# A change to a kernel

A Trainium2 kernel in raw Bass. Each change is traced through the code before it is run; then its result is given, and at the end why.

## The inputs

From the reference program:

~~~python
kernel_name = 'mk_seq_preln_d1_jaxref_r8_791fb4'
_drawn_inputs = setup_inputs
def setup_inputs(seed: int=0):
    np.random.seed(seed)
    _w = jnp.asarray
    def _L0_attn_setup():
        import jax, jax.numpy as jnp
        import numpy as np
        EMBED_DIM = 128
        NUM_HEADS = 16
        HEAD_DIM = EMBED_DIM // NUM_HEADS
        key = jax.random.key(seed)
        kx, kq, kk, kv, ko = jax.random.split(key, 5)
        scale = 1.0 / np.sqrt(EMBED_DIM)
        return {'x': jax.random.normal(kx, (4, 256, EMBED_DIM), dtype=jnp.float32), 'w_q': jax.random.normal(kq, (EMBED_DIM, EMBED_DIM), dtype=jnp.float32) * scale, 'w_k': jax.random.normal(kk, (EMBED_DIM, EMBED_DIM), dtype=jnp.float32) * scale, 'w_v': jax.random.normal(kv, (EMBED_DIM, EMBED_DIM), dtype=jnp.float32) * scale, 'w_o': jax.random.normal(ko, (EMBED_DIM, EMBED_DIM), dtype=jnp.float32) * scale}
    _L0_attn_in = _L0_attn_setup()
    def _L0_ffn_setup():
        import jax, jax.numpy as jnp
        import numpy as np
        B, S, D, E, F, K = (4, 128, 128, 8, 352, 1)
        key = jax.random.key(seed)
        ks = jax.random.split(key, 8)
        sc = 0.02
        return {'x_bsD': jax.random.normal(ks[0], (B, S, D), jnp.float32), 'router_DE': jax.random.normal(ks[1], (D, E), jnp.float32) * sc, 'w1_eDF': jax.random.normal(ks[2], (E, D, F), jnp.float32) * sc, 'w3_eDF': jax.random.normal(ks[3], (E, D, F), jnp.float32) * sc, 'w2_eFD': jax.random.normal(ks[4], (E, F, D), jnp.float32) * sc, 'ws1_DF': jax.random.normal(ks[5], (D, F), jnp.float32) * sc, 'ws3_DF': jax.random.normal(ks[6], (D, F), jnp.float32) * sc, 'ws2_FD': jax.random.normal(ks[7], (F, D), jnp.float32) * sc}
    _L0_ffn_in = _L0_ffn_setup()
    _d = {'L0_attn_x': _L0_attn_in['x'], 'L0_attn_w_q': _L0_attn_in['w_q'], 'L0_attn_w_k': _L0_attn_in['w_k'], 'L0_attn_w_v': _L0_attn_in['w_v'], 'L0_attn_w_o': _L0_attn_in['w_o'], 'L0_ffn_router_DE': _L0_ffn_in['router_DE'], 'L0_ffn_w1_eDF': _L0_ffn_in['w1_eDF'], 'L0_ffn_w3_eDF': _L0_ffn_in['w3_eDF'], 'L0_ffn_w2_eFD': _L0_ffn_in['w2_eFD'], 'L0_ffn_ws1_DF': _L0_ffn_in['ws1_DF'], 'L0_ffn_ws3_DF': _L0_ffn_in['ws3_DF'], 'L0_ffn_ws2_FD': _L0_ffn_in['ws2_FD']}
    _x0 = _d['L0_attn_x']
    _d['L0_attn_x'] = jax.random.normal(jax.random.fold_in(jax.random.key(seed), 1), (4, 1024, 128), dtype=_x0.dtype)
    del _x0
    return _d
def setup_inputs(seed=0):
    import zlib
    import numpy as np
    out = dict(_drawn_inputs(seed))
    spreads = {}
    factors = {'L0_ffn_router_DE': 8.0,
     'L0_ffn_w1_eDF': 8.0,
     'L0_ffn_w3_eDF': 8.0,
     'L0_ffn_w2_eFD': 8.0,
     'L0_ffn_ws1_DF': 5.869,
     'L0_ffn_ws3_DF': 5.863,
     'L0_ffn_ws2_FD': 5.865}
    for name, (base, spread) in spreads.items():
        noise = np.random.default_rng([zlib.crc32(name.encode()), seed]).standard_normal(out[name].shape)
        drawn = base * np.exp(spread * noise) if base else spread * noise
        out[name] = jnp.asarray(drawn.astype(out[name].dtype))
    for name, factor in factors.items():
        out[name] = (out[name] * factor).astype(out[name].dtype)
    return out
~~~

## The kernel

This version passes the check below. Parts that the changes do not touch are left out, as marked.

~~~python
import struct
from contextlib import ExitStack
import concourse.bass as bass
from concourse import mybir
F32 = mybir.dt.float32
BF16 = mybir.dt.bfloat16
ALU = mybir.AluOpType
ACT = mybir.ActivationFunctionType
AX = mybir.AxisListType
P = 128
B, S, D = 4, 1024, 128
H, DH = 16, 8
TB = S // P
T = B * TB
CH = 512
NCH = B * S // CH
CT = CH // P
C0 = S // CH
HG = 4
NG = H // HG
ROWS = 3 * 3 * DH
MROW = 96
STEPS = (S // CH) * TB
AHEAD = 4
UNITS = HG * TB
LEAD = 4
OWN_ORDER = (("T", 0), ("S", 0), ("T", 1), ("T", 2), ("S", 1), ("T", 3))
BORROWED_ORDER = (("T", 0), ("T", 1), ("T", 2), ("S", 0), ("T", 3), ("S", 1))
TWO_ONES = struct.unpack("<f", b"\x80\x3f\x80\x3f")[0]
EPS = 1e-5
E_BITS = 3
E, F = 8, 352
FC = 3
NT = T + E - 1
SHARED_FIRST = 18
ROUTED_BASE = SHARED_FIRST
LAG = 5
SHARED_BASE = SHARED_FIRST + NT
def preln_attention_moe_kernel(nc, x_in, w_q, w_k, w_v, w_o, router, w1, w3, w2, ws1, ws3, ws2, out):
    x_tiles = x_in.rearrange("b (t p) d -> p (b t) d", p=P)
    out_tiles = out.rearrange("b (t p) d -> p (b t) d", p=P)
    q_parts = nc.dram_tensor("q_parts", (H, 3 * DH, B * S), BF16, kind="Internal").ap()
    k_parts = nc.dram_tensor("k_parts", (H, 5 * DH, B * S), BF16, kind="Internal").ap()
    x_sorted = nc.dram_tensor("x_sorted", (NT * P, D), F32, kind="Internal").ap()
    y_sorted = nc.dram_tensor("y_sorted", (NT * P, D), F32, kind="Internal").ap()
    with ExitStack() as ctx:
        def sb(name, shape, dt):
            return ctx.enter_context(nc.sbuf_tensor(name, shape, dt))
        def sem(name):
            return ctx.enter_context(nc.semaphore(name))
        x_sb = sb("x_sb", [P, T, D], F32)
# ... lines 52 to 55 left out
        attn = sb("attn", [P, T, D], F32)
# ... lines 57 to 60 left out
        ident = sb("ident", [P, P], F32)
        w_raw = sb("w_raw", [P, 4, P], F32)
        w_T = sb("w_T", [P, 4, P], F32)
# ... lines 64 to 67 left out
        stats = sb("stats", [P, T, 6], F32)
        mv = sb("mv", [P, T, 2], F32)
        var_eps = sb("var_eps", [P, T], F32)
        std = sb("std", [P, T], F32)
        rstd = sb("rstd", [P, T], F32)
        shift = sb("shift", [P, T], F32)
        newton = sb("newton", [P, T], F32)
        neg_max = sb("neg_max", [P, 2, UNITS], F32)
        max_parts = sb("max_parts", [UNITS, 3, P], BF16)
        max_T = sb("max_T", [UNITS, P], F32)
        out_T = sb("out_T", [P, CH], F32)
        rden = sb("rden", [P, 4, HG], F32)
        attnT = sb("attnT", [P, 2, P], F32)
        w13 = sb("w13", [P, (E + 1) * 2 * F], F32)
        w2_sb = xn[:].rearrange("p t d -> p (t d)")[:, 0:(E + 1) * FC * D]
        router_sb = sb("router_sb", [P, E], F32)
        x2n = v_tok
        x2nT = q_aug[:].rearrange("p a h s -> p (a h s)").bitcast(F32)[:, 0:T * P]
        gated = attn
# ... lines 87 to 89 left out
        def piece(start, shape):
            n = 2 * shape
            return ffn[:, start:start + n].rearrange("p (r n) -> p r n", r=2)
# ... lines 93 to 100 left out
        before = sb("before", [P, P], BF16)
# ... lines 102 to 106 left out
        logits = scratch[:, 0 * T * E:1 * T * E].rearrange("p (t e) -> p t e", t=T)
# ... lines 108 to 127 left out
        ps = ctx.enter_context(nc.psum_tensor("ps", [P, 8, CH], F32))
        ST, ACC = 4, 7
        def st_bank(m):
            return ST + m % 3
        def tr_bank(w):
            return 2 * (w % 2)
# ... lines 134 to 143 left out
        rstd_step = sem("rstd_step")
# ... lines 145 to 163 left out
        max_done = sem("max_done")
# ... lines 165 to 168 left out
        exp_done = sem("exp_done")
# ... lines 170 to 174 left out
        norm_done = sem("norm_done")
        aT_psum = sem("aT_psum")
        aT_ready = sem("aT_ready")
        proj_psum = sem("proj_psum")
        x2_ready = sem("x2_ready")
        stored = sem("stored")
        ffn_w_loaded = sem("ffn_w_loaded")
        w2_clear = sem("w2_clear")
        consts = sem("consts")
        zero_rows = sem("zero_rows")
        stats2_done = sem("stats2_done")
        mv2_done = sem("mv2_done")
        var2_done = sem("var2_done")
        std2_done = sem("std2_done")
        x2n_ready = sem("x2n_ready")
        x2T_psum = sem("x2T_psum")
        x2T_ready = sem("x2T_ready")
        logits_psum = sem("logits_psum")
        route_step = sem("route_step")
        top_ready = sem("top_ready")
# ... lines 195 to 216 left out
        def pipeline(eng, n, position):
            for i in range(4):
                position(i, i)
            turns = (n - 1 - 4) // 2
            with eng.Fori(4, 3 + 2 * turns, 2) as i:
                position(i, 4)
                position(i + 1, 5)
            for i in range(4 + 2 * turns, n + 2):
                position(i, i)
        def load_group(sp, row, g):
            heads = slice(g * HG, (g + 1) * HG)
            tok = bass.ds(row * S, S)
            for c in range(3):
                rows = slice(c * 3 * DH, (c + 1) * 3 * DH)
                sp.dma_start(q_aug[rows, g, :, :],
                             q_parts[heads, :, tok].rearrange("h r t -> r h t")).then_inc(aug_loaded[g], 16)
                sp.dma_start(k_aug[rows, g, :, :],
                             k_parts[heads, c * DH:(c + 3) * DH, tok].rearrange("h r t -> r h t")
                             ).then_inc(aug_loaded[g], 16)
        LOADS = 6 * 16
        MROWS = 3 * 16
        def load_max_rows(sp, g):
            for c in range(3):
                dst = q_aug[MROW + c:MROW + c + 1, g, :, :].rearrange("o h (t q) -> o (h t) q", q=P)
                sp.dma_start(dst, max_parts[:, c, :]
                             ).then_inc(mrow_loaded[g], 16)
        def ring_free(eng, signal, base, i, near):
            if near >= 2:
                eng.wait_ge(signal, base + i - 1)
            elif base:
                eng.wait_ge(signal, base)
        def has(i, n):
            return not isinstance(i, int) or i < n
        @block.sync
        def _(sp):
            def load_x(b):
                sp.dma_start(x_sb[:, b * TB:(b + 1) * TB, :],
                             x_tiles[:, b * TB:(b + 1) * TB, :]).then_inc(x_loaded[b], 16)
            def store_parts(u):
                c, is_k = divmod(u, 2)
                sp.wait_ge(part3_ready, u + 1)
                tok = slice(c * CH, (c + 1) * CH)
                if not is_k:
                    for a in range(3):
                        sp.dma_start(q_parts[:, a * DH:(a + 1) * DH, tok],
                                     parts[:, u % 4, a, :]).then_inc(parts_out[u % 4], 16)
                else:
                    for a in range(5):
                        sp.dma_start(k_parts[:, a * DH:(a + 1) * DH, tok],
                                     parts[:, u % 4, a % 3, :]).then_inc(parts_out[u % 4], 16)
# ... lines 267 to 303 left out
            def batch_row(b, last):
                for g in range(NG):
                    if not (last and g > 0):
                        if g > 0:
                            sp.wait_ge(st_done, (b * NG + g) * HG * STEPS)
                            load_group(sp, b + 1, g - 1)
                        else:
                            sp.wait_ge(st_done, b * NG * HG * STEPS + 1)
                            load_group(sp, b, 3)
                    if not (last and g == NG - 1):
                        sp.wait_ge(max_step, (b * NG + g + 2) * 4)
                        load_max_rows(sp, (g + 1) % NG)
# ... lines 316 to 319 left out
            def load_sorted(i, p):
                sp.dma_start(xs_sb[:, p, :], x_sorted[bass.ds(i * P, P), :]).then_inc(xs_loaded[p], 16)
            def store_y(i, p):
                sp.wait_ge(y_read, ROUTED_BASE + i + 1)
                sp.dma_start(y_sorted[bass.ds(i * P, P), :], y_sb[:, p, :]).then_inc(y_stored[p], 16)
# ... lines 325 to 363 left out
            def made(ins):
                nonlocal n_consts
                n_consts += 1
                ins.then_inc(consts, 1)
                pool.wait_ge(consts, n_consts)
# ... lines 369 to 376 left out
            def copy_v(row, g, slot):
                for j in range(HG):
                    c = (g * HG + j) * DH
                    pool.tensor_copy(v_aug[:, slot, :, j, 0:DH],
                                     v_tok[:, bass.ds(row * TB, TB), c:c + DH]).then_inc(vaug_ready, 1)
# ... lines 382 to 397 left out
            def batch_row(b, last):
                for g in range(NG):
                    if last and g == NG - 1:
                        continue
                    if g > 0:
                        pool.wait_ge(pv_done, (b * NG + g) * STEPS)
                    else:
                        pool.wait_ge(pv_done, b * NG * STEPS + 1)
                    copy_v(b + (g + 1) // NG, (g + 1) % NG, (g + 1) % 2)
# ... lines 407 to 422 left out
        def _(act):
            def root(call, tiles):
                act.wait_ge(var_done, call + 1)
                act.activation(std[:, tiles], var_eps[:, tiles], ACT.Sqrt).then_inc(std_done, 1)
            def keep_v(c, bank):
                act.wait_ge(v_psum, c + 1)
                act.activation(v_tok[:, CT * c:CT * (c + 1), :],
                               ps[:, bank, :].rearrange("p (t e) -> p t e", e=P), ACT.Copy).then_inc(v_ready, 1)
# ... lines 431 to 435 left out
            for c in range(C0):
                for k in range(2):
# ... lines 438 to 440 left out
                    act.wait_ge(resid_ready, u + 1)
                    act.activation(parts[:, u % 4, 1, :], resid[:, u % 2, :], ACT.Copy).then_inc(part2_ready, 1)
                keep_v(c, 4 + c % 2)
            root(1, slice(TB, T))
            def normalise(t):
                act.activation(xn[:, t, :], x_sb[:, t, :], ACT.Identity, bias=shift[:, t:t + 1],
                               scale=rstd[:, t:t + 1]).then_inc(xn_ready, 1)
            act.wait_ge(shift_ready, 1)
            for t in range(CT * C0, CT * (C0 + 1)):
                normalise(t)
            for c in range(C0, NCH):
                act.wait_ge(xT_psum, c + 1)
                act.activation(xnT[:, c * CH:(c + 1) * CH], ps[:, 4, :], ACT.Copy).then_inc(xT_ready, 1)
                if c + 1 < NCH:
                    for t in range(CT * (c + 1), CT * (c + 2)):
                        normalise(t)
                for u in (2 * c, 2 * c + 1):
                    act.wait_ge(part3_ready, 4 if u == 4 else u - 1)
                    act.wait_ge(parts_out[u % 4], 16 * (3, 5)[u % 2] * (u // 4))
                    act.wait_ge(qk_psum, u + 1)
                    act.activation(resid[:, u % 2, :], ps[:, 5 + u % 2, :], ACT.Copy).then_inc(stage_ready, 1)
                    act.wait_ge(stage_ready, u - 2 * C0 + 1)
                    act.activation(parts[:, u % 4, 0, :], resid[:, u % 2, :], ACT.Copy).then_inc(part1_ready, 1)
                keep_v(c, 7)
                for u in (2 * c, 2 * c + 1):
                    act.wait_ge(resid_ready, u + 1)
                    act.activation(parts[:, u % 4, 1, :], resid[:, u % 2, :], ACT.Copy).then_inc(part2_ready, 1)
            for i in range(4):
                act.wait_ge(parts_out[i], 16 * (3, 5)[i % 2] * NCH // 2)
            def batch_row(b, last):
                for n in range(NG * STEPS):
                    for j in range(HG):
                        act.wait_ge(st_done, (b * NG * STEPS + n) * HG + j + 1)
                        if n >= 2 and j == 0:
                            act.wait_ge(pv_done, b * NG * STEPS + n - 1)
                        act.activation(probs[:, n % 2, j, :], ps[:, st_bank(n % STEPS * HG + j), :],
                                       ACT.Exp).then_inc(exp_done, 1)
                        if n % TB == 0 and n > 0 and j == 3:
                            copy_acc(b, n // TB - 1)
                copy_acc(b, NG * STEPS // TB - 1)
            def copy_acc(b, half):
                halves = NG * STEPS // TB
                act.wait_ge(pv_done, b * NG * STEPS + (half + 1) * TB)
                if half >= 2:
                    act.wait_ge(o_psum, b * halves + half - 1)
                act.activation(o_rows[:, half % 2, :], ps[:, ACC, :], ACT.Copy).then_inc(acc_copied, 1)
            with act.Fori(0, B - 1) as b:
                batch_row(b, False)
            batch_row(B - 1, True)
            for t in range(T):
                act.wait_ge(aT_psum, t + 1)
                if t >= 2:
                    act.wait_ge(proj_psum, t - 1)
                act.activation(attnT[:, t % 2, :], ps[:, t % 2, 0:P], ACT.Copy).then_inc(aT_ready, 1)
            act.wait_ge(var2_done, 1)
            act.activation(std[:], var_eps[:], ACT.Sqrt).then_inc(std2_done, 1)
            for c in range(NCH):
                act.wait_ge(x2T_psum, c + 1)
                act.activation(x2nT[:, c * CH:(c + 1) * CH], ps[:, c % 2, :], ACT.Copy).then_inc(x2T_ready, 1)
            act.wait_ge(top_ready, 1)
            act.activation(gate_e[:], top[:], ACT.Exp, scale=-1.0).then_inc(gate_exp, 1)
            def silu(base, i, near):
                act.wait_ge(h_done, base + i + 1)
                ring_free(act, g_ready, base, i, near)
                act.activation(silu_sb[:, near % 2, :], ps[:, near % 2, 0:F], ACT.Silu).then_inc(silu_done, 1)
            def place_shared(base, tile, i, near):
                ring_free(act, h_done, base, i, near)
                act.activation(xT_sb[:, near % 2, :], x2nT[:, bass.ds((tile + i) * P, P)], ACT.Copy
                               ).then_inc(ffn_x_ready, 1)
            def place_routed(i, near):
                act.wait_ge(xsT_psum, i + 1)
                ring_free(act, h_done, ROUTED_BASE, i, near)
                act.activation(xT_sb[:, near % 2, :], ps[:, 4, 0:P], ACT.Copy).then_inc(ffn_x_ready, 1)
            def shared_run(base, tile, n):
                def position(i, near):
                    if near == 0:
                        place_shared(base, tile, 0, 0)
                    if has(i + 1, n):
                        place_shared(base, tile, i + 1, near + 1)
                    if has(i, n):
                        silu(base, i, near)
                return position
            def routed(i, near):
# ... lines 524 to 529 left out
                if near >= 2:
                    p = near % 2
                    act.wait_ge(y_psum, ROUTED_BASE + i - 1)
                    if near >= 4:
                        act.wait_ge(y_stored[p], (i - p - 2) * 8)
                    act.activation(y_sb[:, p, :], ps[:, 7, 0:P], ACT.Copy).then_inc(y_read, 1)
            pipeline(act, SHARED_FIRST, shared_run(0, 0, SHARED_FIRST))
            pipeline(act, NT, routed)
            pipeline(act, T - SHARED_FIRST, shared_run(SHARED_BASE, SHARED_FIRST, T - SHARED_FIRST))
        @block.tensor
        def _(pe):
# ... lines 541 to 545 left out
            def turn_tokens(c, bank):
                pe.wait_ge(xn_ready, CT * (c + 1))
                for i in range(CT):
                    mm = pe.transpose(ps[:, bank, i * P:(i + 1) * P], xn[:, CT * c + i, :], ident[:])
                mm.then_inc(xT_psum, 1)
            def project_qk(c, k, bank):
                pe.wait_ge(xT_ready, c + 1)
                pe.matmul(ps[:, bank, :], w_T[:, k, :], xnT[:, c * CH:(c + 1) * CH],
                          start=True, stop=True).then_inc(qk_psum, 1)
            def project_v(c, bank):
                for t in range(CT * c, CT * (c + 1)):
                    mm = pe.matmul(ps[:, bank, t % CT * P:(t % CT + 1) * P], xnT[:, t * P:(t + 1) * P], w_T[:, 2, :],
                                   start=True, stop=True)
                mm.then_inc(v_psum, 1)
# ... lines 560 to 586 left out
            def score_unit(row, w):
                g, u = divmod(w, UNITS)
                j, t = divmod(u, TB)
                if u == 0:
                    pe.wait_ge(aug_loaded[g % NG], (row + g // NG + 1) * LOADS)
                for half in range(2):
                    mm = pe.matmul(ps[:, tr_bank(w) + half, :], q_aug[0:MROW, g % NG, j, t * P:(t + 1) * P],
                                   k_aug[0:MROW, g % NG, j, half * CH:(half + 1) * CH], start=True, stop=True)
                mm.then_inc(s_done, 1)
            def scores_T(n, j):
                g, s = divmod(n, STEPS)
                half, t = divmod(s, TB)
                pe.matmul(ps[:, st_bank(s * HG + j), :], k_aug[:, g % NG, j, t * P:(t + 1) * P],
                          q_aug[:, g % NG, j, half * CH:(half + 1) * CH], start=True, stop=True
                          ).then_inc(st_done, 1)
            def max_transpose(group, parity, w):
                pe.wait_ge(max_done, (group + 1) * UNITS)
                pe.transpose(ps[0:UNITS, tr_bank(w), 0:P], neg_max[:, parity, :], ident[:]).then_inc(maxT_psum, 1)
            def out_transpose(b, half, w):
                pe.wait_ge(acc_copied, b * 2 * NG + half + 1)
                for i in range(4):
                    mm = pe.transpose(ps[:, tr_bank(w), i * P:(i + 1) * P], o_rows[:, half % 2, i * P:(i + 1) * P],
                                      ident[:])
                mm.then_inc(o_psum, 1)
            for c, stage in preparations[:AHEAD]:
                prepare(c, stage)
            pe.wait_ge(xT_ready, C0)
            pe.wait_ge(resid_ready, 2 * C0)
            for w in range(UNITS + 2 * LEAD):
                if w >= 2:
                    pe.wait_ge(max_done, w - 1)
                score_unit(0, w)
                for c, stage in preparations[AHEAD + w * 2 // 3:AHEAD + (w + 1) * 2 // 3]:
                    prepare(c, stage)
            pe.wait_ge(stage_ready, 2 * (NCH - C0))
            pe.wait_ge(v_ready, NCH)
            pe.wait_ge(max_done, UNITS + 2 * LEAD - 1)
            max_transpose(0, 0, UNITS + 2 * LEAD)
            pe.wait_ge(mrow_loaded[0], MROWS)
            for j in range(HG):
                if j == 3:
                    pe.wait_ge(exp_done, 1)
                scores_T(0, j)
            def values(b, n):
                g, s = divmod(n, STEPS)
                half, t = divmod(s, TB)
                if s == 0:
                    pe.wait_ge(vaug_ready, (b * NG + g + 1) * HG)
                if t == 0 and n > 0:
                    pe.wait_ge(acc_copied, b * 2 * NG + n // TB)
                pe.wait_ge(exp_done, (b * NG * STEPS + n + 1) * HG)
                for j in range(HG):
                    mm = pe.matmul(ps[32 * j:32 * j + 32, ACC, :], v_aug[:, g % 2, t, j, :],
                                   probs[:, n % 2, j, :], start=(t == 0), stop=(t == TB - 1),
                                   tile_position=(0, 32 * j))
                mm.then_inc(pv_done, 1)
            def batch_row(b, last):
                per_row = NG * STEPS
                for n in range(per_row):
                    g, s = divmod(n, STEPS)
                    if n == per_row - 1:
                        values(b, n)
                    borrowed = n == 0 or n > 2 and s in (2, TB + 2) or s == STEPS - LEAD + 1
                    for kind, j in (OWN_ORDER, BORROWED_ORDER)[borrowed]:
                        if kind == "T":
                            if last and n == per_row - 1:
                                continue
                            m = (n + 1) % STEPS * HG + j
                            if m == 0:
                                pe.wait_ge(mrow_loaded[(g + 1) % NG], (b + (g + 1) // NG + 1) * MROWS)
                            used = {0: 1, 1: 4, 2: 4}.get(m, 3)
                            pe.wait_ge(exp_done, (b * per_row + n + 1) * HG + j - used + 1)
                            scores_T(n + 1, j)
                        else:
                            w = UNITS + 2 * LEAD + 2 * n + j
                            if last and w >= NG * UNITS:
                                continue
                            pe.wait_ge(max_done, b * NG * UNITS + w - 1)
                            if j == 0 and s in (2, TB + 2) and n > 2:
                                pe.wait_ge(out_kept, b * 2 * NG + n // TB)
                            if j == 0 and n == 0:
                                pe.wait_ge(max_kept, 1)
                            if j == 0 and s == STEPS - LEAD + 1:
                                pe.wait_ge(max_kept, b * NG + g + 2)
                            score_unit(b, w)
                    if n < per_row - 1:
                        values(b, n)
                    w = UNITS + 2 * LEAD + 2 * (n + 1)
                    if s % TB == 1 and n > 1 or s == STEPS - LEAD and not (last and g == NG - 1):
                        pe.wait_ge(max_done, b * NG * UNITS + min(w - 1, NG * UNITS if last else w))
                        if last and g == NG - 1:
                            pe.wait_ge(out_kept, b * 2 * NG + n // TB - 1)
                    if s == STEPS - LEAD and not (last and g == NG - 1):
                        max_transpose(b * NG + g + 1, (g + 1) % 2, w)
                    if s % TB == 1 and n > 1:
                        out_transpose(b, n // TB - 1, w)
                pe.wait_ge(max_done, b * NG * UNITS + min(w - 1, NG * UNITS if last else w))
                if last:
                    pe.wait_ge(out_kept, b * 2 * NG + 2 * NG - 1)
                out_transpose(b, 2 * NG - 1, w)
                if not last:
                    pe.wait_ge(out_kept, b * 2 * NG + 2 * NG)
                pe.wait_ge(acc_copied, b * 2 * NG + 2 * NG)
            with pe.Fori(0, B - 1) as b:
                batch_row(b, False)
            batch_row(B - 1, True)
            for t in range(T):
                if t == 0:
                    pe.wait_ge(norm_done, B * 2 * NG)
                if t >= 2:
                    pe.wait_ge(aT_ready, t - 1)
                pe.transpose(ps[:, t % 2, 0:P], attn[:, t, :], ident[:]).then_inc(aT_psum, 1)
                pe.wait_ge(aT_ready, t + 1)
                if t >= 2:
                    pe.wait_ge(x2_ready, t - 1)
                pe.matmul(ps[:, 2 + t % 2, 0:P], attnT[:, t % 2, :], w_T[:, 3, :],
                          start=True, stop=True).then_inc(proj_psum, 1)
            for c in range(NCH):
                pe.wait_ge(x2n_ready, 4 * c + 4)
                if c >= 2:
                    pe.wait_ge(x2T_ready, c - 1)
                for i in range(4):
                    mm = pe.transpose(ps[:, c % 2, i * P:(i + 1) * P], x2n[:, 4 * c + i, :], ident[:])
                mm.then_inc(x2T_psum, 1)
                pe.wait_ge(x2T_ready, c + 1)
                if c == 0:
                    pe.wait_ge(ffn_w_loaded, 16 * 11)
                for i in range(4):
                    t = 4 * c + i
                    mm = pe.matmul(ps[:, 4, t * E:(t + 1) * E], x2nT[:, t * P:(t + 1) * P], router_sb[:],
                                   start=True, stop=True)
            mm.then_inc(logits_psum, 1)
            pe.wait_ge(onehot_ready, 1)
            flat = onehot[:].rearrange("p t e -> p (t e)")
            pe.matmul(ps[:, 5, 0:T * E], before[:], flat, start=True, stop=True)
            pe.matmul(ps[:, 6, 0:T * E], ones[:], flat, start=True, stop=True).then_inc(counts_psum, 1)
            pe.wait_ge(rows_ready, 1)
            def hidden(base, i, near, col):
                p = near % 2
                pe.wait_ge(ffn_x_ready, base + i + 1)
                ring_free(pe, g_ready, base, i, near)
                for k in range(2):
                    mm = pe.matmul(ps[:, 2 * k + p, 0:F], xT_sb[:, p, :], w13[:, k * F:][:, bass.ds(col, F)],
                                   start=True, stop=True)
                mm.then_inc(h_done, 1)
            def turn_g(base, i, near):
                p = near % 2
                pe.wait_ge(g_ready, base + i + 1)
                ring_free(pe, gT_ready, base, i, near)
                for c in range(FC):
                    f = min(c * P, F - P)
                    mm = pe.transpose(ps[:, 5 + p, c * P:(c + 1) * P], g_sb[:, p, f:f + P], ident[:])
                mm.then_inc(gT_psum, 1)
            def outputs(base, i, near, col):
                pe.wait_ge(gT_ready, base + i + 1)
                if base or near >= 1:
                    pe.wait_ge(y_read, base + i)
                for c in range(FC):
                    mm = pe.matmul(ps[:, 7, 0:D], gT_sb[:, near % 2, c * P:(c + 1) * P],
                                   w2_sb[:, c * D:][:, bass.ds(col, D)], start=(c == 0), stop=(c == FC - 1))
                mm.then_inc(y_psum, 1)
            def shared_run(base, n):
                def position(i, near):
                    if has(i, n):
                        hidden(base, i, near, E * 2 * F)
                    if near >= 1 and has(i - 1, n):
                        turn_g(base, i - 1, near - 1)
                    if near >= 2:
                        outputs(base, i - 2, near - 2, E * FC * D)
                return position
            def turn_x(i, near):
                pe.wait_ge(xs_loaded[near % 2], x_loads(i, near))
                if near >= 1:
                    pe.wait_ge(ffn_x_ready, ROUTED_BASE + i)
                pe.transpose(ps[:, 4, 0:P], xs_sb[:, near % 2, :], ident[:]).then_inc(xsT_psum, 1)
            def x_loads(i, near):
                return (i - near % 2) * 8 + 16
            def expert_of(i):
                return pe.value_load(tile_expert[0:1, bass.ds(i, 1)], min_val=0, max_val=E - 1)
            def head(i, near, col):
                if near == 0:
                    turn_x(0, 0)
                if has(i + 1, NT):
                    turn_x(i + 1, near + 1)
                if has(i, NT):
                    hidden(ROUTED_BASE, i, near, col)
            def rest(i, near, col):
                if near >= 1 and has(i - 1, NT):
                    turn_g(ROUTED_BASE, i - 1, near - 1)
                if near >= 2:
                    outputs(ROUTED_BASE, i - 2, near - 2, col)
            def head_alone(i):
                head(i, i, expert_of(i) * (2 * F) if i < NT else None)
            def rest_alone(i):
                rest(i, i, expert_of(i - 2) * (FC * D) if i >= 2 else None)
# ... lines 782 to 790 left out
                    def col(k, width):
                        return pe.snap(((four >> (E_BITS * k)) & (E - 1)) * width)
# ... lines 793 to 806 left out
        def _(dve):
# ... lines 808 to 821 left out
            def refine(base, part):
                r, n = rstd[:, part], newton[:, part]
                dve.wait_ge(rstd_step, base + 1)
                dve.tensor_tensor(n, r, r, ALU.mult).then_inc(rstd_step, 1)
                dve.wait_ge(rstd_step, base + 2)
                dve.tensor_tensor(n, n, var_eps[:, part], ALU.mult).then_inc(rstd_step, 1)
                dve.wait_ge(rstd_step, base + 3)
                dve.tensor_scalar(n, n, -0.5, 1.5, ALU.mult, ALU.add).then_inc(rstd_step, 1)
                dve.wait_ge(rstd_step, base + 4)
                dve.tensor_tensor(r, r, n, ALU.mult).then_inc(rstd_step, 1)
                dve.wait_ge(rstd_step, base + 5)
            layer_norm_stats(0, (0, TB))
            def normalise(t):
                dve.tensor_scalar(xn[:, t, :], x_sb[:, t, :], mv[:, t, 0:1], rstd[:, t:t + 1],
                                  ALU.subtract, ALU.mult).then_inc(xn_ready, 1)
# ... lines 837 to 857 left out
            def row_max(base, w):
                dve.wait_ge(s_done, base + w + 1)
                u = w % UNITS
                dve.tensor_reduce(neg_max[:, w // UNITS % 2, u:u + 1], ps[:, tr_bank(w):tr_bank(w) + 2, :],
                                  mybir.AxisListType.XY, ALU.max, negate=True).then_inc(max_done, 1)
            def split_max(group, slot_free, w):
                dve.wait_ge(maxT_psum, group + 1)
                if slot_free is not None:
                    dve.wait_ge(*slot_free)
                if slot_free is not None:
                    dve.wait_ge(max_step, group * 4)
                dve.tensor_copy(max_T[:], ps[0:UNITS, tr_bank(w), 0:P]).then_inc(max_kept, 1)
                dve.wait_ge(max_kept, group + 1)
                dve.tensor_copy(max_parts[:, 0, :], max_T[:]).then_inc(max_step, 1)
                dve.wait_ge(max_step, group * 4 + 1)
                dve.tensor_tensor(max_T[:], max_T[:], max_parts[:, 0, :], ALU.subtract).then_inc(max_step, 1)
                dve.wait_ge(max_step, group * 4 + 2)
                dve.tensor_copy(max_parts[:, 1, :], max_T[:]).then_inc(max_step, 1)
                dve.wait_ge(max_step, group * 4 + 3)
                dve.tensor_tensor(max_parts[:, 2, :], max_T[:], max_parts[:, 1, :],
                                  ALU.subtract).then_inc(max_step, 1)
            for w in range(UNITS + 2 * LEAD):
                row_max(0, w)
            split_max(0, None, UNITS + 2 * LEAD)
            def norm(b, half, w):
                g, q = divmod(half, 2)
                dve.wait_ge(o_psum, b * 2 * NG + half + 1)
                if half > 0:
                    dve.wait_ge(norm_done, b * 2 * NG + half)
                dve.tensor_copy(out_T[:], ps[:, tr_bank(w), :]).then_inc(out_kept, 1)
                dve.wait_ge(out_kept, b * 2 * NG + half + 1)
                src = out_T[:].rearrange("p (t h r) -> p t h r", t=4, h=HG)
                dve.reciprocal(rden[:], src[:, :, :, DH]).then_inc(rden_ready, 1)
                dve.wait_ge(rden_ready, b * 2 * NG + half + 1)
                dst = attn[:, bass.ds(b * TB + 4 * q, 4), g * HG * DH:(g + 1) * HG * DH]
                dve.tensor_tensor(dst.rearrange("p t (h d) -> p t h d", d=DH), src[:, :, :, 0:DH],
                                  rden[:].rearrange("p t (h o) -> p t h o", o=1).broadcast_to([P, 4, HG, DH]),
                                  ALU.mult).then_inc(norm_done, 1)
            def batch_row(b, last):
                for n in range(NG * STEPS):
                    g, s = divmod(n, STEPS)
                    w = UNITS + 2 * LEAD + 2 * n
                    if s == STEPS - LEAD + 1 and not (last and g == NG - 1):
                        split_max(b * NG + g + 1, (mrow_loaded[g], (b + 1) * MROWS), w)
                    if n % TB == 2 and n > 2:
                        norm(b, n // TB - 1, w)
                    for v in (w, w + 1):
                        if not (last and v >= NG * UNITS):
                            row_max(b * NG * UNITS, v)
                norm(b, 2 * NG - 1, w + 2)
                dve.wait_ge(norm_done, (b + 1) * 2 * NG)
            with dve.Fori(0, B - 1) as b:
                batch_row(b, False)
            batch_row(B - 1, True)
            for t in range(T):
                dve.wait_ge(proj_psum, t + 1)
                dve.tensor_tensor(x_sb[:, t, :], ps[:, 2 + t % 2, 0:P], x_sb[:, t, :], ALU.add).then_inc(x2_ready, 1)
                dve.wait_ge(x2_ready, t + 1)
                dve.bn_stats(stats[:, t, :], x_sb[:, t, :]).then_inc(stats2_done, 1)
            for t in range(T):
                dve.wait_ge(stats2_done, t + 1)
                dve.bn_aggr(mv[:, t, :], stats[:, t, :]).then_inc(mv2_done, 1)
            dve.wait_ge(mv2_done, T)
            dve.tensor_scalar(var_eps[:], mv[:, :, 1], EPS, None, ALU.add).then_inc(var2_done, 1)
            dve.wait_ge(std2_done, 1)
            dve.reciprocal(rstd[:], std[:]).then_inc(rstd_step, 1)
            refine(10, slice(0, T))
            for t in range(T):
                dve.tensor_scalar(x2n[:, t, :], x_sb[:, t, :], mv[:, t, 0:1], rstd[:, t:t + 1],
                                  ALU.subtract, ALU.mult).then_inc(x2n_ready, 1)
            def over_experts(a):
                return a.rearrange("p (t o) -> p t o", o=1).broadcast_to([P, T, E])
            def over_tokens(a):
                return a.rearrange("p (o e) -> p o e", o=1).broadcast_to([P, T, E])
            n_steps = 0
            def step(ins):
                nonlocal n_steps
                n_steps += 1
                ins.then_inc(route_step, 1)
                dve.wait_ge(route_step, n_steps)
            dve.wait_ge(consts, 8)
            dve.wait_ge(logits_psum, 1)
            step(dve.tensor_copy(logits.rearrange("p t e -> p (t e)"), ps[:, 4, 0:T * E]))
            dve.tensor_reduce(top[:], logits, AX.X, ALU.max).then_inc(top_ready, 1)
            dve.wait_ge(top_ready, 1)
            step(dve.tensor_tensor(cand, logits, over_experts(top[:]), ALU.not_equal))
            step(dve.scalar_tensor_tensor(out=cand, in0=cand, scalar=float(2 * E), in1=expert_no[:],
                                          op0=ALU.mult, op1=ALU.add))
            step(dve.tensor_reduce(choice[:], cand, AX.X, ALU.min))
# ... lines 947 to 950 left out
            dve.tensor_tensor(gated[:], x2n[:], gate[:].rearrange("p (t o) -> p t o", o=1).broadcast_to([P, T, D]),
                              ALU.mult).then_inc(gated_ready, 1)
            dve.wait_ge(counts_psum, 1)
            per_tile = ps[:, 6, 0:T * E].rearrange("p (t e) -> p t e", e=E)
# ... lines 955 to 974 left out
            step(dve.tensor_reduce(tile_sum[:], tile_cmp[:], AX.X, ALU.add))
            dve.tensor_scalar(tile_expert[:], tile_sum[:], float(E - 1), None, ALU.min).then_inc(table_ready, 1)
            step(dve.tensor_scalar(tile_e[:], tile_sum[:], float(E - 1), None, ALU.min))
            step(dve.scalar_tensor_tensor(out=packed[:], in0=tile_e[0:1, 4:NT], scalar=float(E),
# ... lines 979 to 983 left out
            def gate_hidden(base, i, near):
                p = near % 2
                dve.wait_ge(silu_done, base + i + 1)
                ring_free(dve, gT_psum, base, i, near)
                dve.tensor_tensor(g_sb[:, p, :], silu_sb[:, p, :], ps[:, 2 + p, 0:F], ALU.mult).then_inc(g_ready, 1)
            def keep_gT(base, i, near):
                p = near % 2
                dve.wait_ge(gT_psum, base + i + 1)
                ring_free(dve, y_psum, base, i, near)
                dve.tensor_copy(gT_sb[:, p, :], ps[:, 5 + p, 0:FC * P]).then_inc(gT_ready, 1)
            def shared_run(base, tile, n):
                def position(i, near):
                    if has(i, n):
                        gate_hidden(base, i, near)
                    if near >= 1 and has(i - 1, n):
                        keep_gT(base, i - 1, near - 1)
                    if near >= 2:
                        dve.wait_ge(y_psum, base + i - 1)
                        x_t = x_sb[:, bass.ds(tile + i - 2, 1), :].rearrange("p o d -> p (o d)")
                        dve.tensor_tensor(x_t, ps[:, 7, 0:D], x_t, ALU.add).then_inc(y_read, 1)
                return position
            def routed(i, near):
                if has(i, NT):
                    gate_hidden(ROUTED_BASE, i, near)
                if near >= 1 and has(i - 1, NT):
                    keep_gT(ROUTED_BASE, i - 1, near - 1)
# ... lines 1010 to 1018 left out
_INS = ["L0_attn_x", "L0_attn_w_q", "L0_attn_w_k", "L0_attn_w_v", "L0_attn_w_o", "L0_ffn_router_DE",
        "L0_ffn_w1_eDF", "L0_ffn_w3_eDF", "L0_ffn_w2_eFD", "L0_ffn_ws1_DF", "L0_ffn_ws3_DF", "L0_ffn_ws2_FD"]
_OUTS = [((B, S, D), "float32")]
def kernel(**inputs):
# ... lines 1023 to 1027 left out
    for name in _INS:
        a = np.ascontiguousarray(inputs[name])
        arrays[name] = a
        args.append(nc.dram_tensor(name, a.shape, mybir.dt.from_np(a.dtype), kind="ExternalInput").ap())
    outs = []
    for i, (shape, dtype) in enumerate(_OUTS):
        dt = mybir.dt.from_np(np.dtype(dtype))
        outs.append(nc.dram_tensor(f"out_{i}", shape, dt, kind="ExternalOutput").ap())
# ... lines 1036 to 1039 left out
~~~

## The check

Each version is built for the chip and then run in the instruction-level simulator with its race detector on. The run must end, and the outputs must be finite and agree with the reference within bounds. A version can fail by a data race, a semaphore race, a deadlock, NaN or inf, wrong values, a read of memory that it has not written, or a refusal by the build. The simulator fills memory that was never written with NaN and refuses most reads of bytes that still belong to an earlier tile.

## Change 1, to the kernel above

~~~diff
--- before.py
+++ after.py
@@ -27,6 +27,7 @@
 OWN_ORDER = (("T", 0), ("S", 0), ("T", 1), ("T", 2), ("S", 1), ("T", 3))
 BORROWED_ORDER = (("T", 0), ("T", 1), ("T", 2), ("S", 0), ("T", 3), ("S", 1))
 TWO_ONES = struct.unpack("<f", b"\x80\x3f\x80\x3f")[0]
+BESIDE = range(NCH - 1)
 EPS = 1e-5
 E_BITS = 3
 E, F = 8, 352
@@ -77,7 +78,7 @@
         max_T = sb("max_T", [UNITS, P], F32)
         out_T = sb("out_T", [P, CH], F32)
         rden = sb("rden", [P, 4, HG], F32)
-        attnT = sb("attnT", [P, 2, P], F32)
+        attnT = sb("attnT", [P, 2, CH], F32)
         w13 = sb("w13", [P, (E + 1) * 2 * F], F32)
         w2_sb = xn[:].rearrange("p t d -> p (t d)")[:, 0:(E + 1) * FC * D]
         router_sb = sb("router_sb", [P, E], F32)
@@ -185,7 +186,7 @@
         stats2_done = sem("stats2_done")
         mv2_done = sem("mv2_done")
         var2_done = sem("var2_done")
-        std2_done = sem("std2_done")
+        newton2_step = sem("newton2_step")
         x2n_ready = sem("x2n_ready")
         x2T_psum = sem("x2T_psum")
         x2T_ready = sem("x2T_ready")
@@ -477,7 +478,21 @@
                                        ACT.Exp).then_inc(exp_done, 1)
                         if n % TB == 0 and n > 0 and j == 3:
                             copy_acc(b, n // TB - 1)
+                        s = n - (NG - 1) * STEPS
+                        if last and s >= 0 and j == 1:
+                            if s % 2 and (s - 1) // 2 in BESIDE:
+                                keep_attnT((s - 1) // 2, 1)
+                            if s % 2 == 0 and (s - 6) // 2 in BESIDE:
+                                keep_x2nT((s - 6) // 2, 1)
                 copy_acc(b, NG * STEPS // TB - 1)
+            def keep_attnT(c, bank):
+                act.wait_ge(aT_psum, c + 1)
+                if c >= 2:
+                    act.wait_ge(proj_psum, c - 1)
+                act.activation(attnT[:, c % 2, :], ps[:, bank, :], ACT.Copy).then_inc(aT_ready, 1)
+            def keep_x2nT(c, bank):
+                act.wait_ge(x2T_psum, c + 1)
+                act.activation(x2nT[:, c * CH:(c + 1) * CH], ps[:, bank, :], ACT.Copy).then_inc(x2T_ready, 1)
             def copy_acc(b, half):
                 halves = NG * STEPS // TB
                 act.wait_ge(pv_done, b * NG * STEPS + (half + 1) * TB)
@@ -487,16 +502,10 @@
             with act.Fori(0, B - 1) as b:
                 batch_row(b, False)
             batch_row(B - 1, True)
-            for t in range(T):
-                act.wait_ge(aT_psum, t + 1)
-                if t >= 2:
-                    act.wait_ge(proj_psum, t - 1)
-                act.activation(attnT[:, t % 2, :], ps[:, t % 2, 0:P], ACT.Copy).then_inc(aT_ready, 1)
-            act.wait_ge(var2_done, 1)
-            act.activation(std[:], var_eps[:], ACT.Sqrt).then_inc(std2_done, 1)
-            for c in range(NCH):
-                act.wait_ge(x2T_psum, c + 1)
-                act.activation(x2nT[:, c * CH:(c + 1) * CH], ps[:, c % 2, :], ACT.Copy).then_inc(x2T_ready, 1)
+            keep_x2nT(NCH - 3, 1)
+            keep_attnT(NCH - 1, 4)
+            keep_x2nT(NCH - 2, 1)
+            keep_x2nT(NCH - 1, 4)
             act.wait_ge(top_ready, 1)
             act.activation(gate_e[:], top[:], ACT.Exp, scale=-1.0).then_inc(gate_exp, 1)
             def silu(base, i, near):
@@ -640,6 +649,47 @@
                                    probs[:, n % 2, j, :], start=(t == 0), stop=(t == TB - 1),
                                    tile_position=(0, 32 * j))
                 mm.then_inc(pv_done, 1)
+            def turn_attn(c, bank):
+                if c == 0:
+                    pe.wait_ge(norm_done, (B - 1) * 2 * NG)
+                    pe.wait_ge(max_done, B * NG * UNITS)
+                elif c < NCH - 1:
+                    pe.wait_ge(aT_ready, c)
+                    if c >= 3:
+                        pe.wait_ge(x2T_ready, c - 2)
+                    if c == NCH - 2:
+                        pe.wait_ge(norm_done, B * 2 * NG - 1)
+                else:
+                    pe.wait_ge(norm_done, B * 2 * NG)
+                for i in range(CT):
+                    mm = pe.transpose(ps[:, bank, i * P:(i + 1) * P], attn[:, CT * c + i, :], ident[:])
+                mm.then_inc(aT_psum, 1)
+            def project_out(c, bank):
+                pe.wait_ge(aT_ready, c + 1)
+                if 0 < c < NCH - 1:
+                    pe.wait_ge(x2_ready, c)
+                for i in range(CT):
+                    mm = pe.matmul(ps[:, bank, i * P:(i + 1) * P], attnT[:, c % 2, i * P:(i + 1) * P],
+                                   w_T[:, 3, :], start=True, stop=True)
+                mm.then_inc(proj_psum, 1)
+            def turn_x2n(c, bank):
+                pe.wait_ge(x2n_ready, c + 1)
+                if c < NCH - 1:
+                    pe.wait_ge(aT_ready, min(c + 3, NCH - 1))
+                    if c > 0:
+                        pe.wait_ge(x2T_ready, c)
+                for i in range(CT):
+                    mm = pe.transpose(ps[:, bank, i * P:(i + 1) * P], x2n[:, CT * c + i, :], ident[:])
+                mm.then_inc(x2T_psum, 1)
+            def route(c):
+                pe.wait_ge(x2T_ready, c + 1)
+                if c == 0:
+                    pe.wait_ge(ffn_w_loaded, 16 * 11)
+                for t in range(CT * c, CT * (c + 1)):
+                    mm = pe.matmul(ps[:, 3, t * E:(t + 1) * E], x2nT[:, t * P:(t + 1) * P], router_sb[:],
+                                   start=True, stop=True)
+                if c == NCH - 1:
+                    mm.then_inc(logits_psum, 1)
             def batch_row(b, last):
                 per_row = NG * STEPS
                 for n in range(per_row):
@@ -680,6 +730,18 @@
                         max_transpose(b * NG + g + 1, (g + 1) % 2, w)
                     if s % TB == 1 and n > 1:
                         out_transpose(b, n // TB - 1, w)
+                    if last and g == NG - 1:
+                        c, odd = divmod(s, 2)
+                        if odd:
+                            if c in BESIDE:
+                                project_out(c, 2)
+                            if c - 2 in BESIDE:
+                                turn_x2n(c - 2, 1)
+                        else:
+                            if c - 3 in BESIDE:
+                                route(c - 3)
+                            if c in BESIDE:
+                                turn_attn(c, 1)
                 pe.wait_ge(max_done, b * NG * UNITS + min(w - 1, NG * UNITS if last else w))
                 if last:
                     pe.wait_ge(out_kept, b * 2 * NG + 2 * NG - 1)
@@ -690,32 +752,14 @@
             with pe.Fori(0, B - 1) as b:
                 batch_row(b, False)
             batch_row(B - 1, True)
-            for t in range(T):
-                if t == 0:
-                    pe.wait_ge(norm_done, B * 2 * NG)
-                if t >= 2:
-                    pe.wait_ge(aT_ready, t - 1)
-                pe.transpose(ps[:, t % 2, 0:P], attn[:, t, :], ident[:]).then_inc(aT_psum, 1)
-                pe.wait_ge(aT_ready, t + 1)
-                if t >= 2:
-                    pe.wait_ge(x2_ready, t - 1)
-                pe.matmul(ps[:, 2 + t % 2, 0:P], attnT[:, t % 2, :], w_T[:, 3, :],
-                          start=True, stop=True).then_inc(proj_psum, 1)
-            for c in range(NCH):
-                pe.wait_ge(x2n_ready, 4 * c + 4)
-                if c >= 2:
-                    pe.wait_ge(x2T_ready, c - 1)
-                for i in range(4):
-                    mm = pe.transpose(ps[:, c % 2, i * P:(i + 1) * P], x2n[:, 4 * c + i, :], ident[:])
-                mm.then_inc(x2T_psum, 1)
-                pe.wait_ge(x2T_ready, c + 1)
-                if c == 0:
-                    pe.wait_ge(ffn_w_loaded, 16 * 11)
-                for i in range(4):
-                    t = 4 * c + i
-                    mm = pe.matmul(ps[:, 4, t * E:(t + 1) * E], x2nT[:, t * P:(t + 1) * P], router_sb[:],
-                                   start=True, stop=True)
-            mm.then_inc(logits_psum, 1)
+            route(NCH - 3)
+            turn_x2n(NCH - 2, 1)
+            route(NCH - 2)
+            pe.wait_ge(exp_done, B * NG * STEPS * HG)
+            turn_attn(NCH - 1, 4)
+            project_out(NCH - 1, 5)
+            turn_x2n(NCH - 1, 4)
+            route(NCH - 1)
             pe.wait_ge(onehot_ready, 1)
             flat = onehot[:].rearrange("p t e -> p (t e)")
             pe.matmul(ps[:, 5, 0:T * E], before[:], flat, start=True, stop=True)
@@ -893,6 +937,39 @@
                 dve.tensor_tensor(dst.rearrange("p t (h d) -> p t h d", d=DH), src[:, :, :, 0:DH],
                                   rden[:].rearrange("p t (h o) -> p t h o", o=1).broadcast_to([P, 4, HG, DH]),
                                   ALU.mult).then_inc(norm_done, 1)
+            def finish_rows(c, bank):
+                tiles = slice(CT * c, CT * (c + 1))
+                dve.wait_ge(proj_psum, c + 1)
+                x_c = x_sb[:, tiles, :].rearrange("p t d -> p (t d)")
+                dve.tensor_tensor(x_c, ps[:, bank, :], x_c, ALU.add).then_inc(x2_ready, 1)
+                dve.wait_ge(x2_ready, c + 1)
+                for t in range(CT * c, CT * (c + 1)):
+                    dve.bn_stats(stats[:, t, :], x_sb[:, t, :]).then_inc(stats2_done, 1)
+                for t in range(CT * c, CT * (c + 1)):
+                    dve.wait_ge(stats2_done, t + 1)
+                    dve.bn_aggr(mv[:, t, :], stats[:, t, :]).then_inc(mv2_done, 1)
+                dve.wait_ge(mv2_done, CT * (c + 1))
+                v, r, n = var_eps[:, tiles], rstd[:, tiles], newton[:, tiles]
+                dve.tensor_scalar(v, mv[:, tiles, 1], EPS, None, ALU.add).then_inc(var2_done, 1)
+                dve.wait_ge(var2_done, c + 1)
+                n_steps = 0
+                def step(ins):
+                    nonlocal n_steps
+                    n_steps += 1
+                    ins.then_inc(newton2_step, 1)
+                    dve.wait_ge(newton2_step, 14 * c + n_steps)
+                bits = r.bitcast(mybir.dt.int32)
+                step(dve.tensor_scalar(bits, v.bitcast(mybir.dt.int32), 1, None, ALU.logical_shift_right))
+                step(dve.tensor_scalar(bits, bits, -1, 0x5F3759DF, ALU.mult, ALU.add))
+                for _ in range(3):
+                    step(dve.tensor_tensor(n, r, r, ALU.mult))
+                    step(dve.tensor_tensor(n, n, v, ALU.mult))
+                    step(dve.tensor_scalar(n, n, -0.5, 1.5, ALU.mult, ALU.add))
+                    step(dve.tensor_tensor(r, r, n, ALU.mult))
+                for t in range(CT * c, CT * (c + 1)):
+                    ins = dve.tensor_scalar(x2n[:, t, :], x_sb[:, t, :], mv[:, t, 0:1], rstd[:, t:t + 1],
+                                            ALU.subtract, ALU.mult)
+                ins.then_inc(x2n_ready, 1)
             def batch_row(b, last):
                 for n in range(NG * STEPS):
                     g, s = divmod(n, STEPS)
@@ -904,27 +981,14 @@
                     for v in (w, w + 1):
                         if not (last and v >= NG * UNITS):
                             row_max(b * NG * UNITS, v)
+                    if last and g == NG - 1 and s % 2 == 0 and s // 2 - 1 in BESIDE:
+                        finish_rows(s // 2 - 1, 2)
                 norm(b, 2 * NG - 1, w + 2)
                 dve.wait_ge(norm_done, (b + 1) * 2 * NG)
             with dve.Fori(0, B - 1) as b:
                 batch_row(b, False)
             batch_row(B - 1, True)
-            for t in range(T):
-                dve.wait_ge(proj_psum, t + 1)
-                dve.tensor_tensor(x_sb[:, t, :], ps[:, 2 + t % 2, 0:P], x_sb[:, t, :], ALU.add).then_inc(x2_ready, 1)
-                dve.wait_ge(x2_ready, t + 1)
-                dve.bn_stats(stats[:, t, :], x_sb[:, t, :]).then_inc(stats2_done, 1)
-            for t in range(T):
-                dve.wait_ge(stats2_done, t + 1)
-                dve.bn_aggr(mv[:, t, :], stats[:, t, :]).then_inc(mv2_done, 1)
-            dve.wait_ge(mv2_done, T)
-            dve.tensor_scalar(var_eps[:], mv[:, :, 1], EPS, None, ALU.add).then_inc(var2_done, 1)
-            dve.wait_ge(std2_done, 1)
-            dve.reciprocal(rstd[:], std[:]).then_inc(rstd_step, 1)
-            refine(10, slice(0, T))
-            for t in range(T):
-                dve.tensor_scalar(x2n[:, t, :], x_sb[:, t, :], mv[:, t, 0:1], rstd[:, t:t + 1],
-                                  ALU.subtract, ALU.mult).then_inc(x2n_ready, 1)
+            finish_rows(NCH - 1, 5)
             def over_experts(a):
                 return a.rearrange("p (t o) -> p t o", o=1).broadcast_to([P, T, E])
             def over_tokens(a):
@@ -937,7 +1001,7 @@
                 dve.wait_ge(route_step, n_steps)
             dve.wait_ge(consts, 8)
             dve.wait_ge(logits_psum, 1)
-            step(dve.tensor_copy(logits.rearrange("p t e -> p (t e)"), ps[:, 4, 0:T * E]))
+            step(dve.tensor_copy(logits.rearrange("p t e -> p (t e)"), ps[:, 3, 0:T * E]))
             dve.tensor_reduce(top[:], logits, AX.X, ALU.max).then_inc(top_ready, 1)
             dve.wait_ge(top_ready, 1)
             step(dve.tensor_tensor(cand, logits, over_experts(top[:]), ALU.not_equal))
~~~

### Trace

1. The diff in order.
- Header: `BESIDE = range(NCH - 1)`, chunks 0..6.
- `attnT` grows from [P,2,P] to [P,2,CH] fp32, 3072 bytes more per partition.
- `std2_done` gives way to `newton2_step`.
- ACT: `keep_attnT` and `keep_x2nT` enter the last group of the last row after `j == 1`. Four calls follow the row, and the per-tile loops go.
- PE: `turn_attn`, `project_out`, `turn_x2n` and `route` use banks 1, 2, 1 and 3, beside s = 0..15 of group 3. The tail uses banks 4 and 5.
- DVE: `finish_rows` per chunk, with an integer rsqrt seed. Logits are read from bank 3.
- Counts of `aT_psum`, `aT_ready`, `proj_psum`, `x2_ready`, `x2n_ready` and `var2_done` now go per chunk, up to 8.

2. Space: large buffers are declared in left-out lines (52-55, 57-60), so no total can be formed. Growth is 3 KiB.

3. Are banks 0-3 free at n=48? Score units in the last row need w = 40+2n+j < 128, so the last are at n=43. `turn_attn(0)` waits `max_done` >= 512, which is B*NG*UNITS, so every `row_max` has read its banks. `out_transpose` uses w = 40+2(n+1), always even, hence bank 0 only. Banks 1, 2 and 3 are unshared with it.

4. Bank 1 alternates. PE order: s=4 `turn_attn(2)`, s=5 `turn_x2n(0)`, s=6 `turn_attn(3)`. `turn_x2n(0)` waits `aT_ready` >= 3, the ACT read of chunk 2. `turn_attn(3)` waits `x2T_ready` >= 1, the read of x2n chunk 0. Last trips: `turn_x2n(4)` at s=13 waits `aT_ready` >= 7; `turn_x2n(5)` at s=15 waits `x2T_ready` >= 5. Each new write therefore follows the previous read.

5. Bank 2: `project_out(c)` waits `x2_ready` >= c, the DVE read of chunk c-1. Bank 3 receives only PE writes until `logits_psum`; each route matmul is a complete group in its own columns. The Trainium skill's "PSUM — Partial Sum Buffer" page says `first_mm` clears bits, not data, so earlier logits survive.

6. Is `attn` complete when turned? Chunks 0..5 belong to rows 0..2, covered by `norm_done` >= 24. Chunk 6 is row 3, q=0; half 6 makes `norm_done` 31, and `turn_attn(6)` waits for B*8-1 = 31. Chunk 7 waits for 32. The values are written first.

7. Does x2n overwrite `v_tok` under Pool? The last `copy_v` is for group 3. PE waits `vaug_ready` >= 64 at s=0 of group 3 before `values(b, 48)`, and `project_out(0)` comes later, at n=49. DVE writes x2n only after `proj_psum` >= 1. Ordered.

8. Does `x2nT` overwrite live `q_aug`? It takes T*P*4 = 16384 bytes. One group is HG*S*2 = 8192 bytes, so the view covers groups 0 and 1. From n=48 on, `scores_T` reads group 3. The ACT write follows `x2T_psum`, issued on PE after all reads of groups 0 and 1, and matmuls complete in program order by the tensor engine page. No overlap.

9. DVE arithmetic: the shift takes an int32 view of `var_eps`. The subtraction from 0x5F3759DF goes through fp32, as the Trainium skill's VectorE page says integers are exact only below 2^24. Rounding near 1.6e9 is at most 64 units, which in mantissa terms is about 1e-5 of r. Three Newton steps absorb that. Each step waits `14 * c + n_steps`, and 2+12 = 14 matches.

10. Do the engines advance through group 3? At s=13, ACT reaches `keep_attnT(6)` after exp j=1, and needs `aT_psum` >= 7 from PE at s=12. That PE call waits `norm_done` >= 31, from DVE at s=10. DVE's `finish_rows(5)` at s=12 needs `proj_psum` >= 6, from PE at s=11. At s=14 ACT does `keep_x2nT(4)`, fed by PE at s=13; PE does `route(4)`; DVE does `finish_rows(6)`, fed by `project_out(6)` at s=13. At s=15 PE does `turn_x2n(5)`, needing `x2n_ready` >= 6, already given. The loop ends with `aT_psum` = 7, `aT_ready` = 7, `x2T_psum` = 6 and `x2T_ready` = 5.

11. ACT's last `copy_acc` gives `acc_copied` = 32; PE does `out_transpose(b, 7, w)` and DVE `norm` 7, giving `norm_done` = 32. Both leave `batch_row`.

12. Does the tail order agree on PE and ACT? PE's list: `route(NCH - 3)`, `turn_x2n(NCH - 2, 1)`, `route(NCH - 2)`, the `exp_done` wait, `turn_attn(NCH - 1, 4)`. ACT's list: `keep_x2nT(NCH - 3, 1)`, `keep_attnT(NCH - 1, 4)`, `keep_x2nT(NCH - 2, 1)`, `keep_x2nT(NCH - 1, 4)`. ACT's chunk 5 copy raises `x2T_ready` to 6, and PE's `route(5)` passes. `turn_x2n(6, 1)` waits `x2n_ready` >= 7, `aT_ready` >= 7 and `x2T_ready` >= 6, all met, and raises `x2T_psum` to 7.

13. PE then enters `route(6)`: `pe.wait_ge(x2T_ready, c + 1)` asks for 7. The seventh increment is in `keep_x2nT(6, 1)`. Before that ACT stands in `keep_attnT(7, 4)`, at `act.wait_ge(aT_psum, c + 1)`, asking for 8. The eighth `aT_psum` increment is in `turn_attn(7, 4)`, which PE issues only after `route(6)`.

14. Could another increment open it? `x2T_ready` is raised only in `keep_x2nT`, six times so far (five beside the loop, one after), and `aT_psum` only in `turn_attn`, seven times. The old loops that raised them are removed. Each engine takes its stream in program order, so neither wait can be passed over. DVE sits in `finish_rows(7, 5)` at `proj_psum` >= 8 and supplies neither semaphore. The cycle is closed and independent of timing.

15. Remaining places: `project_out(7, 5)` and bank 4 follow the full `exp_done` wait. The weight loads behind `ffn_w_loaded` are issued in left-out lines and are not judged here; they do not alter the cycle.

16. Weighing: the group 3 interleave has matching waits and no race was found there. The tail has a certain circular wait: PE needs `x2T_ready` 7, ACT needs `aT_psum` 8, each behind the other. The forecast is a deadlock after the last attention row, on every schedule.

Verdict before the run: it deadlocks (chance of passing: 3 in 100).

### Result

The version deadlocked.

~~~text
DeadlockException: Deadlock detected!
simulate(): machine quiescent with 33 timeline(s) still parked — deadlock:
  core 0 I-10001: parked on SemWait { wait: SyncWait { sync_type: semaphore, id: 156, ant_name: Some("proj_psum"), wait_mode: sem_ge_imm, wait_value: Some(8), wait_reg: None }, receive_overhead_ns: 7 }
  core 0 I-3137: parked on SemWait { wait: SyncWait { sync_type: semaphore, id: 154, ant_name: Some("aT_psum"), wait_mode: sem_ge_imm, wait_value: Some(8), wait_reg: None }, receive_overhead_ns: 4 }
  core 0 I-394: parked on SemWait { wait: SyncWait { sync_type: semaphore, id: 180, ant_name: Some("scattered"), wait_mode: sem_ge_imm, wait_value: Some(512), wait_reg: None }, receive_overhead_ns: 0 }
[cut]
~~~

## Trying a fix

Steps 12 to 14 found it: I-3137 parked on `aT_psum` 8 is ACT's `keep_attnT(7, 4)`, and I-10001 on `proj_psum` 8 is DVE downstream; PE's `x2T_ready` 7 wait is cut. ACT must copy x2n chunk 6 first; swapping its two calls leaves PE's order alone.

~~~diff
--- before.py
+++ after.py
@@ -504,6 +504,6 @@
             batch_row(B - 1, True)
             keep_x2nT(NCH - 3, 1)
+            keep_x2nT(NCH - 2, 1)
             keep_attnT(NCH - 1, 4)
-            keep_x2nT(NCH - 2, 1)
             keep_x2nT(NCH - 1, 4)
             act.wait_ge(top_ready, 1)
~~~

`keep_x2nT(6, 1)` needs only `x2T_psum` 7 and raises `x2T_ready` to 7, so `route(6)` passes, `turn_attn(7, 4)` gives `aT_psum` 8, and `project_out(7, 5)` frees DVE. Bank 4 is still read before `turn_x2n(7, 4)`, because `project_out` waits for `aT_ready` 8. Counts and space stay the same. The remaining risk is a fault in the unreached tail, or a left-out wait on a semaphore whose count changed. Chance of passing: 87 in 100.

The patched version passed the check.

The run confirms that the swap ends the deadlock and that the unreached tail also passes; the patched version was not run on a chip. The patch cures the fault and keeps the change's interleave. "ACT must copy x2n chunk 6 first" is too strong: by the code, PE could instead issue `route(NCH - 2)` after `project_out(NCH - 1, 5)`, which no run tested.

## Why change 1 failed

The deciding rule comes from the code: a wait must not stand before the instruction that its own supplier waits for. Before the change, the old loops took all attention tiles before any x2n chunk on both PE and ACT, so their orders agreed. A chip would hang too (not run): the Trainium skill's page on debugging hangs names unsatisfiable semaphore waits as a cause, and this cycle holds on every schedule.

The trace in hindsight. The forecast of the deadlock was right, and steps 12 to 14 decided it; their counts hold on a recount. The patched version leaves the group 3 interleave of steps 3 to 11 unchanged and passes, so the check found no race, wrong value or space failure there; that settles nothing about the chip. Step 8 takes the group size of `q_aug` from slices, since its declaration is left out, and step 15 leaves the `ffn_w_loaded` loads unjudged for a like reason.

To carry over. When loops on several engines are replaced by a hand-unrolled pipeline tail, write each engine's tail calls side by side and check that every wait's supplier is issued before the supplier's engine waits, directly or through a third engine, on something later in the waiter's own list.
